# A change to a kernel

A Trainium2 kernel in Tile. Each change is traced through the code before it is run; then its result is given, and at the end why.

## The inputs

The reference program's inputs, by name, type and shape:

~~~text
x: float32 [64, 32, 256]
ctx_512: float32 [64, 257, 128]
L0_xattn_Wq: float32 [256, 1024]
L0_xattn_Wk: float32 [128, 1024]
L0_xattn_Wv: float32 [128, 1024]
L0_xattn_Wo: float32 [1024, 256]
L0_xattn_bo: float32 [256]
L0_attn_Wq: float32 [256, 256]
L0_attn_bq: float32 [256]
L0_attn_Wk: float32 [256, 256]
L0_attn_bk: float32 [256]
L0_attn_Wv: float32 [256, 256]
L0_attn_bv: float32 [256]
L0_attn_Wo: float32 [256, 256]
L0_attn_bo: float32 [256]
L0_attn_nrope_freq: float32 [1]
L0_ffn_Wr: float32 [8, 256]
L0_ffn_br: float32 [8]
L0_ffn_Wl1: float32 [8, 256, 1024]
L0_ffn_bl1: float32 [8, 1024]
L0_ffn_Wl2: float32 [8, 512, 256]
L0_ffn_bl2: float32 [8, 256]
L0_ffn_biases_N: float32 [8]
~~~

## The kernel

This version passes the check below.

~~~python
import math
from contextlib import ExitStack
import concourse.bass as bass
import concourse.tile as tile
from concourse import mybir
from concourse.masks import make_identity
from concourse._compat import with_exitstack
FP = mybir.dt.float32
U32 = mybir.dt.uint32
AF = mybir.ActivationFunctionType
ALU = mybir.AluOpType
AX = mybir.AxisListType
PSUM = bass.MemoryType.PSUM
P = 128
D = 256
TOK = 2048
NT = TOK // P
SEQ = 32
NB = 64
KVD = 128
M = 257
MC = 2
ML = MC * P
XH = 16
HD = 64
AH = 4
NE = 8
HID = 512
CAP = TOK
RW = D + NE + 1
NBK = (2 * TOK) // P + NE - 1
W1LEN = 2 * 2 * HID + 8
W2LEN = 4 * D
WBUF = 3
EPS = 1e-5
BASE = 10000.0
MIN_L = 1.0 - 17 / 100.0
SDT_L = (BASE - MIN_L * BASE) * 2.0
ANGLE = 2.0 * math.pi / (SEQ - 1)
QK_SCALE = HD**-0.5
@with_exitstack
def block_kernel(
    ctx: ExitStack,
    tc: tile.TileContext,
    x: bass.AP,
    ctx_t: bass.AP,
    ctx_a: bass.AP,
    ctx_last: bass.AP,
    xwq_t: bass.AP,
    xwk_t: bass.AP,
    xwv_t: bass.AP,
    xwo: bass.AP,
    xbo: bass.AP,
    awqkv: bass.AP,
    abqkv: bass.AP,
    awo: bass.AP,
    abo: bass.AP,
    freq: bass.AP,
    wr_t: bass.AP,
    br: bass.AP,
    bias_n: bass.AP,
    wall1: bass.AP,
    wall2: bass.AP,
    b2: bass.AP,
    out: bass.AP,
):
    nc = tc.nc
    SP = mybir.EngineType.SP
    ctx.enter_context(tc.manual_schedule(engines={SP}))
    const = ctx.enter_context(tc.tile_pool(name="const", bufs=1))
    ps = ctx.enter_context(tc.tile_pool(name="ps", bufs=3, space=PSUM))
    copies = [0]
    def evacuate(dst, src):
        copies[0] += 1
        if copies[0] % 2:
            nc.vector.tensor_copy(dst, src)
        else:
            nc.scalar.copy(dst, src)
    ident = const.tile([P, P], FP, name="ident")
    make_identity(nc, ident)
    minus_half = const.tile([P, 1], FP, name="minus_half")
    nc.gpsimd.memset(minus_half, -0.5)
    zero = const.tile([P, 1], FP, name="zero")
    nc.gpsimd.memset(zero, 0.0)
    half_pi = const.tile([P, 1], FP, name="half_pi")
    nc.gpsimd.memset(half_pi, math.pi / 2)
    expert_id = const.tile([P, NE], FP, name="expert_id")
    nc.gpsimd.iota(
        expert_id, [[1, NE]], base=0, channel_multiplier=0, allow_small_or_imprecise_dtypes=True
    )
    def load(dst, src):
        nc.sync.dma_start(out=dst, in_=src)
    xs = [const.tile([P, D], FP, name=f"x{t}") for t in range(NT)]
    xbo_bc = const.tile([P, D], FP, name="xbo_bc")
    w_qk = const.tile([P, XH, 2, KVD], FP, name="w_qk")
    w_vo = const.tile([P, XH, D], FP, name="w_vo")
    attn = ExitStack()
    kvp = attn.enter_context(tc.tile_pool(name="kv", bufs=2))
    def load_context(t):
        kvT = kvp.tile([P, 4, M], FP, tag="kvT", name=f"kvT{t}")
        kvA = kvp.tile([P, 4, MC, KVD], FP, tag="kvA", name=f"kvA{t}")
        load(kvT, ctx_t[:, 4 * t : 4 * t + 4, :])
        load(kvA, ctx_a[:, 4 * t : 4 * t + 4, :, :])
        return kvT, kvA
    setup = ExitStack()
    raw = setup.enter_context(tc.tile_pool(name="raw", bufs=1))
    xwq_sb = raw.tile([P, XH // 2, D], FP, name="xwq_sb")
    xwk_sb = raw.tile([P, XH // 2, KVD], FP, name="xwk_sb")
    xwv_sb = raw.tile([P, XH // 2, KVD], FP, name="xwv_sb")
    xwo_sb = raw.tile([P, XH // 2, D], FP, name="xwo_sb")
    load(xwq_sb, xwq_t.rearrange("(c p) k -> p c k", p=P))
    load(xwk_sb, xwk_t.rearrange("(c p) k -> p c k", p=P))
    for t in range(2):
        load(xs[t], x[t * P : (t + 1) * P, :])
    load(xwv_sb, xwv_t.rearrange("(c p) k -> p c k", p=P))
    load(xwo_sb, xwo.rearrange("(c p) k -> p c k", p=P))
    context0 = load_context(0)
    last_sb = const.tile([P, NB], FP, name="last_sb")
    load(last_sb, ctx_last)
    load(xbo_bc, xbo.partition_broadcast(P))
    for h in range(XH):
        c, r = h // 2, (h % 2) * HD
        pq = ps.tile([P, 2, KVD], FP, tag="s", name=f"pq{h}")
        for k in range(2):
            nc.tensor.matmul(
                pq[:, k, :],
                xwq_sb[r : r + HD, c, k * P : (k + 1) * P],
                xwk_sb[r : r + HD, c, :],
                start=True,
                stop=True,
            )
        if h % 2:
            nc.vector.tensor_scalar_mul(w_qk[:, h, :, :], pq, QK_SCALE)
        else:
            nc.scalar.mul(w_qk[:, h, :, :], pq, QK_SCALE)
    for h in range(XH):
        c, r = h // 2, (h % 2) * HD
        pv = ps.tile([P, D], FP, tag="t", name=f"pv{h}")
        nc.tensor.matmul(
            pv, xwv_sb[r : r + HD, c, :], xwo_sb[r : r + HD, c, :], start=True, stop=True
        )
        evacuate(w_vo[:, h, :], pv)
    u_last = tc.dram_tile([4, NB * 4, D], FP, name="u_last")
    u_sb = raw.tile([P, XH // 2, D], FP, name="u_sb")
    for c in range(XH // 2):
        pu = ps.tile([P, D], FP, tag="t", name=f"pu{c}")
        for r in range(2):
            nc.tensor.matmul(
                pu[r * NB : (r + 1) * NB, :], last_sb, w_vo[:, 2 * c + r, :],
                start=True, stop=True,
            )
        evacuate(u_sb[:, c, :], pu)
    for h4 in range(4):
        r = h4 % 2 * NB
        load(
            u_last[h4].rearrange("(s g) d -> s g d", g=4),
            u_sb[r : r + NB, :, :].rearrange("p (g i) d -> p g i d", i=2)[:, :, h4 // 2, :],
        )
    setup.close()
    awqkv_sb = const.tile([P, 2, 3 * D], FP, name="awqkv_sb")
    awo_sb = const.tile([P, 2, D], FP, name="awo_sb")
    abqkv_bc = const.tile([P, 3 * D], FP, name="abqkv_bc")
    abo_bc = const.tile([P, D], FP, name="abo_bc")
    wr_sb = const.tile([P, 2, NE], FP, name="wr_sb")
    br_bc = const.tile([P, NE], FP, name="br_bc")
    bn_bc = const.tile([P, NE], FP, name="bn_bc")
    b2_sb = const.tile([NE, D], FP, name="b2_sb")
    base = const.tile([P, 1], FP, name="base")
    load(base, freq.partition_broadcast(P))
    load(awqkv_sb, awqkv.rearrange("(c p) k -> p c k", p=P))
    load(abqkv_bc, abqkv.partition_broadcast(P))
    load(awo_sb, awo.rearrange("(c p) k -> p c k", p=P))
    load(abo_bc, abo.partition_broadcast(P))
    load(wr_sb, wr_t.rearrange("(c p) k -> p c k", p=P))
    load(br_bc, br.partition_broadcast(P))
    load(bn_bc, bias_n.partition_broadcast(P))
    load(b2_sb, b2)
    cos = const.tile([P, 1, 16], FP, name="cos")
    sin = const.tile([P, 1, 16], FP, name="sin")
    with tc.tile_pool(name="rope", bufs=1) as rp:
        pos = rp.tile([P, 1], FP, name="pos")
        for s in range(P // SEQ):
            nc.gpsimd.iota(
                pos[s * SEQ : (s + 1) * SEQ, :],
                [[0, 1]],
                base=0,
                channel_multiplier=1,
                allow_small_or_imprecise_dtypes=True,
            )
        expo = rp.tile([P, 16], FP, name="expo")
        nc.gpsimd.iota(
            expo, [[-1, 16]], base=0, channel_multiplier=0, allow_small_or_imprecise_dtypes=True
        )
        expo16 = rp.tile([P, 16], FP, name="expo16")
        nc.vector.tensor_scalar(expo16, expo, 1.0 / 16.0, None, ALU.mult)
        sig = rp.tile([P, 1], FP, name="sig")
        nc.scalar.activation(sig, base, AF.Sigmoid, bias=zero)
        base2 = rp.tile([P, 1], FP, name="base2")
        nc.vector.tensor_scalar(base2, sig, SDT_L, MIN_L * BASE, ALU.mult, ALU.add)
        base16 = rp.tile([P, 16], FP, name="base16")
        nc.vector.tensor_copy(base16, base2.to_broadcast([P, 16]))
        inv_freq = rp.tile([P, 16], FP, name="inv_freq")
        nc.gpsimd.tensor_tensor(inv_freq, base16, expo16, ALU.pow)
        ang = rp.tile([P, 16], FP, name="ang")
        nc.vector.tensor_scalar(ang, inv_freq, pos, ANGLE, ALU.mult, ALU.mult)
        s4 = rp.tile([P, 16], FP, name="s4")
        c4 = rp.tile([P, 16], FP, name="c4")
        nc.scalar.activation(s4, ang, AF.Sin, bias=zero, scale=0.25)
        nc.scalar.activation(c4, ang, AF.Sin, bias=half_pi, scale=-0.25)
        s2 = rp.tile([P, 16], FP, name="s2")
        c2 = rp.tile([P, 16], FP, name="c2")
        nc.vector.scalar_tensor_tensor(s2, s4, 2.0, c4, ALU.mult, ALU.mult)
        nc.vector.tensor_mul(c2, s4, s4)
        nc.vector.tensor_scalar(c2, c2, -2.0, 1.0, ALU.mult, ALU.add)
        nc.vector.scalar_tensor_tensor(sin[:, 0, :], s2, 2.0, c2, ALU.mult, ALU.mult)
        nc.vector.tensor_mul(s4, s2, s2)
        nc.vector.tensor_scalar(cos[:, 0, :], s4, -2.0, 1.0, ALU.mult, ALU.add)
    routed = tc.dram_tile([NE * CAP, RW], FP, name="routed")
    diag = [const.tile([P, AH, P], FP, name=f"diag{i}") for i in range(2)]
    for d in diag:
        nc.gpsimd.memset(d, 0.0)
    u_ring = [const.tile([P, D], FP, name=f"u{i}") for i in range(3)]
    p_last = [
        [const.tile([P, 32], FP, name=f"p_last{i}_{b}") for b in range(4)] for i in range(2)
    ]
    for u in u_ring:
        nc.gpsimd.memset(u, 0.0)
    for ring in p_last:
        for p in ring:
            nc.gpsimd.memset(p, 0.0)
    def iota(shape, pattern, base, by_partition, name):
        it = const.tile([P] + shape, FP, name=name)
        nc.gpsimd.iota(
            it,
            pattern,
            base=base,
            channel_multiplier=by_partition,
            allow_small_or_imprecise_dtypes=True,
        )
        return it
    ones = const.tile([P, P], FP, name="ones")
    nc.gpsimd.memset(ones, 1.0)
    before = iota([P], [[1, P]], 0, -1, "before")
    nc.vector.tensor_scalar(before, before, 0.0, None, ALU.is_gt)
    region = iota([1, NE], [[0, 1], [CAP, NE]], 0, 0, "region")
    expert_id2 = iota([2, NE], [[0, 2], [1, NE]], 0, 0, "expert_id2")
    upto = iota([NE, NE], [[1, NE], [-1, NE]], 0, 0, "upto")
    nc.vector.tensor_scalar(upto, upto, 0.0, None, ALU.is_ge)
    blk = iota([NBK, NE], [[1, NBK], [0, NE]], 0, 0, "blk")
    blk_expert = iota([NBK, NE], [[0, NBK], [1, NE]], 0, 0, "blk_expert")
    blk1 = iota([NBK, 1], [[1, NBK], [0, 1]], 0, 0, "blk1")
    row = iota([1], [[0, 1]], 0, 1, "row")
    minus_spare = iota([1], [[0, 1]], -TOK, -1, "minus_spare")
    token = iota([NT], [[P, NT]], 0, 1, "token")
    seen = const.tile([P, NE], FP, name="seen")
    nc.gpsimd.memset(seen, 0.0)
    none = const.tile([P, 1, RW], FP, name="none")
    nc.gpsimd.memset(none, 0.0)
    load(out[TOK : TOK + P, :], none[:, 0, :D])
    with attn:
        qp = attn.enter_context(tc.tile_pool(name="q", bufs=3))
        pp = attn.enter_context(tc.tile_pool(name="p", bufs=3))
        ptp = attn.enter_context(tc.tile_pool(name="pt", bufs=2))
        wk = attn.enter_context(tc.tile_pool(name="wk", bufs=2))
        sm = attn.enter_context(tc.tile_pool(name="sm", bufs=4))
        def normed(t, name, xn=None):
            st = sm.tile([P, 6], FP, tag="st", name=f"st{name}{t}")
            mv = sm.tile([P, 2], FP, tag="mv", name=f"mv{name}{t}")
            nc.vector.bn_stats(st, xs[t])
            nc.vector.bn_aggr(mv, st)
            ve = sm.tile([P, 1], FP, tag="ve", name=f"ve{name}{t}")
            nc.vector.tensor_scalar(ve, mv[:, 1:2], EPS, None, ALU.add)
            rstd = sm.tile([P, 1], FP, tag="rstd", name=f"rstd{name}{t}")
            nc.gpsimd.tensor_tensor(rstd, ve, minus_half, ALU.pow)
            if xn is None:
                xn = wk.tile([P, D], FP, tag="xn", name=f"xn{name}{t}")
            nc.vector.tensor_scalar(xn, xs[t], mv[:, 0:1], rstd, ALU.subtract, ALU.mult)
            return xn
        def transposed(dst, src, n, name):
            pt = ps.tile([P, n, P], FP, tag="t", name=f"tr{name}")
            for k in range(n):
                nc.tensor.transpose(pt[:, k, :], src[:, k * P : (k + 1) * P], ident)
            evacuate(dst, pt)
        def load_last(t):
            for h4 in range(4):
                load(
                    u_ring[t % 3][h4 * 32 : h4 * 32 + 16, :],
                    u_last[h4, 16 * t : 16 * t + 16, :],
                )
        queries = {}
        def cross_queries(c):
            xqT = wk.tile([P, 2, 2 * P], FP, tag="xqT", name=f"xqT{c}")
            for j in range(2):
                t = 2 * c + j
                xn = normed(t, "q")
                transposed(xqT[:, :, j * P : (j + 1) * P], xn, 2, f"q{t}")
            qs = [qp.tile([P, 4, XH, SEQ], FP, tag="q", name=f"q{2 * c + j}") for j in range(2)]
            for j in range(2):
                queries[2 * c + j] = qs[j]
            yield
            for h in range(XH):
                pq = ps.tile([P, 2 * P], FP, tag="a", bufs=2, name=f"pq{c}_{h}")
                for k in range(2):
                    nc.tensor.matmul(
                        pq, w_qk[:, h, k, :], xqT[:, k, :], start=(k == 0), stop=(k == 1)
                    )
                for j in range(2):
                    evacuate(
                        qs[j][:, :, h, :],
                        pq[:, j * P : (j + 1) * P].rearrange("p (b n) -> p b n", n=SEQ),
                    )
                if h % 2:
                    yield
        def cross_probs(t, b, kvT):
            qb = queries[t][:, b, :, :].rearrange("p h n -> p (h n)")
            sums = sm.tile([P, 4], FP, tag="sums", name=f"sums{t}_{b}")
            pr = pp.tile([P, 4, M], FP, tag="pr", name=f"pr{t}_{b}")
            for g in range(4):
                s = ps.tile([P, M], FP, tag="s", name=f"s{t}_{b}_{g}")
                nc.tensor.matmul(
                    s, qb[:, g * P : (g + 1) * P], kvT[:, b, :], start=True, stop=True
                )
                nmx = sm.tile([P, 1], FP, tag="nmx", name=f"nmx{t}_{b}_{g}")
                nc.vector.tensor_reduce(nmx, s, AX.X, ALU.max, negate=True)
                nc.scalar.activation(
                    pr[:, g, :], s, AF.Exp, bias=nmx, accum_out=sums[:, g : g + 1]
                )
            inv = sm.tile([P, 4], FP, tag="inv", name=f"inv{t}_{b}")
            nc.vector.reciprocal(inv, sums)
            for g in range(4):
                nc.vector.tensor_scalar(
                    pr[:, g, :ML], pr[:, g, :ML], inv[:, g : g + 1], None, ALU.mult
                )
            last = p_last[t % 2][b]
            nc.vector.tensor_tensor(last[:, 4 * b : 4 * b + 4], pr[:, :, ML], inv, ALU.mult)
            return pr
        def probs_transposed(t, b, pr, lastT):
            pts = []
            for j in range(MC):
                tp = ps.tile([P, 4 * P], FP, tag="t", name=f"tp{t}_{b}_{j}")
                for g in range(4):
                    nc.tensor.transpose(
                        tp[:, g * P : (g + 1) * P], pr[:, g, j * P : (j + 1) * P], ident
                    )
                pt = ptp.tile([P, 4 * P], FP, tag=f"pt{j}", name=f"pt{t}_{b}_{j}")
                if j == 0:
                    nc.vector.tensor_copy(pt, tp)
                else:
                    nc.scalar.copy(pt, tp)
                pts.append(pt)
            nc.vector.transpose(lastT[:, b, :], p_last[t % 2][b])
            return pts
        def cross_mix(t, b, pts, kvA, cT):
            pa = ps.tile([P, 4 * P], FP, tag="a", bufs=2, name=f"pa{t}_{b}")
            for j in range(MC):
                nc.tensor.matmul(
                    pa, kvA[:, b, j, :], pts[j], start=(j == 0), stop=(j == MC - 1)
                )
            nc.vector.tensor_copy(cT[:, :, b, :], pa.rearrange("p (h n) -> p h n", n=SEQ))
        def cross_output(t, cT, lastT, ut):
            xb = wk.tile([P, D], FP, tag="xb", name=f"xb{t}")
            nc.gpsimd.tensor_tensor(xb, xs[t], xbo_bc, ALU.add)
            po = ps.tile([P, D], FP, tag="a", bufs=2, name=f"po{t}")
            for h in range(XH):
                nc.tensor.matmul(
                    po,
                    cT[:, h, :, :].rearrange("p b n -> p (b n)"),
                    w_vo[:, h, :],
                    start=(h == 0),
                    stop=False,
                )
            nc.tensor.matmul(
                po, lastT.rearrange("p b n -> p (b n)"), ut, start=False, stop=True
            )
            nc.vector.tensor_tensor(xs[t], po, xb, ALU.add)
        def self_attention(t):
            xn = normed(t, "s")
            xaT = wk.tile([P, 2, P], FP, tag="xaT", name=f"xaT{t}")
            transposed(xaT, xn, 2, f"s{t}")
            yield
            qkv = wk.tile([P, 3 * D], FP, tag="qkv", name=f"qkv{t}")
            for lo, hi in ((0, 512), (512, 768)):
                pq = ps.tile([P, hi - lo], FP, tag="a", bufs=2, name=f"pqkv{t}_{lo}")
                for k in range(2):
                    nc.tensor.matmul(
                        pq, xaT[:, k, :], awqkv_sb[:, k, lo:hi], start=(k == 0), stop=(k == 1)
                    )
                nc.vector.tensor_tensor(qkv[:, lo:hi], pq, abqkv_bc[:, lo:hi], ALU.add)
            heads = qkv[:, : 2 * D].rearrange("p (h d) -> p h d", d=HD)
            x1, x2 = heads[:, :, 32:48], heads[:, :, 48:64]
            cb, sb = cos.to_broadcast([P, 2 * AH, 16]), sin.to_broadcast([P, 2 * AH, 16])
            x1s = wk.tile([P, 2 * AH, 16], FP, tag="x1s", name=f"x1s{t}")
            x2s = wk.tile([P, 2 * AH, 16], FP, tag="x2s", name=f"x2s{t}")
            nc.vector.tensor_tensor(x1s, x1, sb, ALU.mult)
            nc.vector.tensor_tensor(x2s, x2, sb, ALU.mult)
            nc.vector.tensor_tensor(x1, x1, cb, ALU.mult)
            nc.vector.tensor_tensor(x2, x2, cb, ALU.mult)
            nc.vector.tensor_tensor(x1, x1, x2s, ALU.subtract)
            nc.vector.tensor_tensor(x2, x2, x1s, ALU.add)
            yield
            qkT = wk.tile([P, 4, P], FP, tag="qkT", name=f"qkT{t}")
            transposed(qkT, qkv, 4, f"qk{t}")
            yield
            sc = wk.tile([P, 2, 2, SEQ], FP, tag="sc", name=f"sc{t}")
            mx = sm.tile([P, 2, 2, 1], FP, tag="amx", name=f"amx{t}")
            for par in range(2):
                pss = ps.tile([P, 2, SEQ], FP, tag="s", name=f"pss{t}_{par}")
                r = par * HD
                for hh in range(2):
                    for b in range(4):
                        nc.tensor.matmul(
                            pss[b * SEQ : (b + 1) * SEQ, hh, :],
                            qkT[r : r + HD, hh, b * SEQ : (b + 1) * SEQ],
                            qkT[r : r + HD, 2 + hh, b * SEQ : (b + 1) * SEQ],
                            start=True,
                            stop=True,
                        )
                nc.vector.tensor_reduce(mx[:, par, :, :], pss, AX.X, ALU.max)
                nc.vector.tensor_tensor(
                    sc[:, par, :, :],
                    pss,
                    mx[:, par, :, :].to_broadcast([P, 2, SEQ]),
                    ALU.subtract,
                )
            scf = sc.rearrange("p a h s -> p (a h) s")
            pr = wk.tile([P, AH, SEQ], FP, tag="apr", name=f"apr{t}")
            nc.scalar.activation(pr, scf, AF.Exp, bias=zero, scale=QK_SCALE)
            sums = sm.tile([P, AH, 1], FP, tag="asums", name=f"asums{t}")
            nc.vector.tensor_reduce(sums, pr, AX.X, ALU.add)
            inv = sm.tile([P, AH, 1], FP, tag="ainv", name=f"ainv{t}")
            nc.vector.reciprocal(inv, sums)
            nc.vector.tensor_tensor(pr, pr, inv.to_broadcast([P, AH, SEQ]), ALU.mult)
            dg = diag[t % 2]
            for b in range(4):
                r = slice(b * SEQ, (b + 1) * SEQ)
                nc.vector.transpose(dg[r, :, r], pr[r, :, :])
            yield
            pot = ps.tile([P, 2, P], FP, tag="a", bufs=2, name=f"pot{t}")
            for h in range(AH):
                par, hh = h % 2, h // 2
                nc.tensor.matmul(
                    pot[par * HD : (par + 1) * HD, hh, :],
                    qkv[:, 2 * D + h * HD : 2 * D + (h + 1) * HD],
                    dg[:, par * 2 + hh, :],
                    start=True,
                    stop=True,
                )
            oT = wk.tile([P, 2, P], FP, tag="oT", name=f"oT{t}")
            evacuate(oT, pot)
            yield
            xb = wk.tile([P, D], FP, tag="xb", name=f"axb{t}")
            nc.gpsimd.tensor_tensor(xb, xs[t], abo_bc, ALU.add)
            po = ps.tile([P, D], FP, tag="a", bufs=2, name=f"apo{t}")
            for k in range(2):
                nc.tensor.matmul(po, oT[:, k, :], awo_sb[:, k, :], start=(k == 0), stop=(k == 1))
            nc.vector.tensor_tensor(xs[t], po, xb, ALU.add)
        def route(t):
            xr = wk.tile([P, RW], FP, tag="xr", name=f"xr{t}")
            normed(t, "r", xr[:, 0:D])
            nc.gpsimd.tensor_copy(xr[:, RW - 1 : RW], token[:, t : t + 1])
            xT = wk.tile([P, 2, P], FP, tag="xrT", name=f"xrT{t}")
            transposed(xT, xr, 2, f"r{t}")
            yield
            pr = ps.tile([P, NE], FP, tag="s", name=f"pr{t}")
            for k in range(2):
                nc.tensor.matmul(pr, xT[:, k, :], wr_sb[:, k, :], start=(k == 0), stop=(k == 1))
            sc = sm.tile([P, NE], FP, tag="rsc", name=f"rsc{t}")
            nc.vector.tensor_tensor(sc, pr, br_bc, ALU.add)
            sel = sm.tile([P, NE], FP, tag="rsel", name=f"rsel{t}")
            nc.vector.tensor_tensor(sel, sc, bn_bc, ALU.add)
            top = sm.tile([P, 8], FP, tag="rtop", name=f"rtop{t}")
            nc.vector.max(top, sel)
            idx = sm.tile([P, 8], U32, tag="ridx", name=f"ridx{t}")
            nc.vector.max_index(idx, top, sel)
            idf = sm.tile([P, 2, 1], FP, tag="ridf", name=f"ridf{t}")
            nc.vector.tensor_copy(idf[:, :, 0], idx[:, 0:2])
            two = sm.tile([P, 2, NE], FP, tag="rtwo", name=f"rtwo{t}")
            nc.vector.tensor_tensor(
                two, expert_id2, idf.to_broadcast([P, 2, NE]), ALU.is_equal
            )
            both = sm.tile([P, NE], FP, tag="rboth", name=f"rboth{t}")
            nc.vector.tensor_tensor(both, two[:, 0, :], two[:, 1, :], ALU.add)
            nmx = sm.tile([P, 1], FP, tag="rnmx", name=f"rnmx{t}")
            nc.vector.tensor_reduce(nmx, sc, AX.X, ALU.max, negate=True)
            ex = sm.tile([P, NE], FP, tag="rex", name=f"rex{t}")
            nc.scalar.activation(ex, sc, AF.Exp, bias=nmx)
            nc.vector.tensor_tensor(ex, ex, both, ALU.mult)
            tot = sm.tile([P, 1], FP, tag="rtot", name=f"rtot{t}")
            nc.vector.tensor_reduce(tot, ex, AX.X, ALU.add)
            inv = sm.tile([P, 1], FP, tag="rinv", name=f"rinv{t}")
            nc.vector.reciprocal(inv, tot)
            ew = xr[:, D : D + NE]
            nc.vector.tensor_scalar(ew, ex, inv, None, ALU.mult)
            yield
            pk = ps.tile([P, NE], FP, tag="s", name=f"pk{t}")
            nc.tensor.matmul(pk, before, both, start=True, stop=False)
            nc.tensor.matmul(pk, ones, seen, start=False, stop=True)
            at = sm.tile([P, 1, NE], FP, tag="rat", name=f"rat{t}")
            nc.vector.tensor_tensor(at[:, 0, :], pk, region[:, 0, :], ALU.add)
            nc.vector.tensor_tensor(seen, seen, both, ALU.add)
            nc.vector.tensor_tensor(two, two, at.to_broadcast([P, 2, NE]), ALU.mult)
            slot = sm.tile([P, 2], FP, tag="rslot", name=f"rslot{t}")
            nc.vector.tensor_reduce(slot, two, AX.X, ALU.add)
            slots = sm.tile([P, 2], U32, tag="rslots", name=f"rslots{t}")
            nc.vector.tensor_copy(slots, slot)
            for k in range(2):
                nc.gpsimd.indirect_dma_start(
                    out=routed[:, :],
                    out_offset=bass.IndirectOffsetOnAxis(ap=slots[:, k : k + 1], axis=0),
                    in_=xr,
                    in_offset=None,
                )
            pw = ps.tile([NE, P], FP, tag="t", name=f"pw{t}")
            nc.tensor.transpose(pw, ew, ident)
            ewT = sm.tile([NE, P], FP, tag="rewT", bufs=2, name=f"rewT{t}")
            nc.vector.tensor_copy(ewT, pw)
            yield
            pb = ps.tile([P, D], FP, tag="a", bufs=2, name=f"pb{t}")
            nc.tensor.matmul(pb, ewT, b2_sb, start=True, stop=True)
            nc.vector.tensor_tensor(xs[t], pb, xs[t], ALU.add)
            nc.sync.dma_start(out=out[t * P : (t + 1) * P, :], in_=xs[t])
        def rest(t, cT, lastT, ut):
            cross_output(t, cT, lastT, ut)
            yield
            yield from self_attention(t)
            yield
            yield from route(t)
        kvs = {0: context0}
        for _ in cross_queries(0):
            pass
        seqs = [(t, b) for t in range(NT) for b in range(4)]
        probs = cross_probs(0, 0, kvs[0][0])
        behind, ahead = iter(()), iter(())
        for n, (t, b) in enumerate(seqs):
            if b == 0:
                cT = wk.tile([P, XH, 4, SEQ], FP, tag="cT", name=f"cT{t}")
                lastT = wk.tile([P, 4, SEQ], FP, tag="lastT", name=f"lastT{t}")
                if t + 1 < NT:
                    kvs[t + 1] = load_context(t + 1)
                if t % 2 == 0 and t + 2 < NT:
                    for j in (t + 2, t + 3):
                        load(xs[j], x[j * P : (j + 1) * P, :])
                if t % 2 == 1 and t + 1 < NT:
                    ahead = cross_queries((t + 1) // 2)
            if b == 2:
                load_last(t)
            if b == 3:
                for _ in ahead:
                    pass
            if n < NE:
                load(
                    routed[n * CAP : (n + 1) * CAP, :].rearrange("(p r) c -> p r c", p=P),
                    none.to_broadcast([P, CAP // P, RW]),
                )
            now = probs
            if n + 1 < len(seqs):
                t1, b1 = seqs[n + 1]
                probs = cross_probs(t1, b1, kvs[t1][0])
            next(behind, None)
            next(ahead, None)
            pts = probs_transposed(t, b, now, lastT)
            next(behind, None)
            next(ahead, None)
            cross_mix(t, b, pts, kvs[t][1], cT)
            next(behind, None)
            next(ahead, None)
            if b == 3:
                for _ in behind:
                    pass
                behind = rest(t, cT, lastT, u_ring[t % 3])
        for _ in behind:
            pass
    with ExitStack() as ffn:
        tb = ffn.enter_context(tc.tile_pool(name="tb", bufs=1))
        xp = ffn.enter_context(tc.tile_pool(name="xp", bufs=5))
        gp = ffn.enter_context(tc.tile_pool(name="gp", bufs=2))
        def small(shape, name, dt=FP):
            return tb.tile([P] + shape, dt, name=name)
        def over_blocks(op, a, b, name):
            by = small([NBK, NE], name + "_by")
            nc.vector.tensor_tensor(by, a, b, op)
            total = small([NBK, 1], name)
            nc.vector.tensor_reduce(total, by, AX.X, ALU.add)
            return by, total
        pc = ps.tile([P, NE], FP, tag="s", name="pc")
        nc.tensor.matmul(pc, ones, seen, start=True, stop=True)
        count = small([1, NE], "count")
        nc.vector.tensor_copy(count[:, 0, :], pc)
        rounded = small([NE], "rounded", U32)
        nc.vector.tensor_scalar(rounded, count[:, 0, :], float(P - 1), None, ALU.add)
        whole = small([NE], "whole", U32)
        nc.vector.tensor_scalar(whole, rounded, 7, None, ALU.logical_shift_right)
        nb = small([1, NE], "nb")
        nc.vector.tensor_copy(nb[:, 0, :], whole)
        nbs = small([NE, NE], "nbs")
        nc.vector.tensor_tensor(nbs, upto, nb.to_broadcast([P, NE, NE]), ALU.mult)
        last = small([1, NE], "last")
        nc.vector.tensor_reduce(last[:, 0, :], nbs, AX.X, ALU.add)
        wide = [P, NBK, NE]
        past, eb = over_blocks(ALU.is_ge, blk, last.to_broadcast(wide), "eb")
        _, begin = over_blocks(ALU.mult, past, nb.to_broadcast(wide), "begin")
        mine = small([NBK, NE], "mine")
        nc.vector.tensor_tensor(mine, blk_expert, eb.to_broadcast(wide), ALU.is_equal)
        _, many = over_blocks(ALU.mult, mine, count.to_broadcast(wide), "many")
        ebf, beginf, manyf, blkf = (a[:, :, 0] for a in (eb, begin, many, blk1))
        place = small([NBK], "place")
        nc.vector.tensor_tensor(place, blkf, beginf, ALU.subtract)
        nc.vector.tensor_scalar(place, place, float(P), row, ALU.mult, ALU.add)
        valid = small([NBK], "valid")
        nc.vector.tensor_tensor(valid, place, manyf, ALU.is_lt)
        spare = small([NBK], "spare")
        nc.vector.tensor_scalar(spare, valid, 1.0, minus_spare, ALU.subtract, ALU.mult)
        meta = small([3, NBK], "meta", U32)
        top = small([NBK], "top")
        nc.vector.tensor_tensor(top, blkf, beginf, ALU.subtract)
        nc.vector.tensor_scalar(top, top, float(P), None, ALU.mult)
        nc.vector.scalar_tensor_tensor(top, ebf, float(CAP), top, ALU.mult, ALU.add)
        nc.vector.tensor_scalar(meta[:, 0, :], top, float(NE * CAP - P), None, ALU.min)
        nc.vector.tensor_scalar(meta[:, 1, :], ebf, float(NE - 1), None, ALU.min)
        other = small([NBK], "other")
        nc.vector.tensor_tensor(other[:, WBUF:], ebf[:, WBUF:], ebf[:, :-WBUF], ALU.not_equal)
        nc.gpsimd.memset(other[:, :WBUF], 1.0)
        nc.vector.scalar_tensor_tensor(
            meta[:, 2, :], ebf, float(NE), other, ALU.is_lt, ALU.mult
        )
        w1buf = [tb.tile([P, W1LEN], FP, name=f"w1buf{i}") for i in range(WBUF)]
        w2buf = [tb.tile([P, W2LEN], FP, name=f"w2buf{i}") for i in range(WBUF)]
        def number(k, b, most):
            return nc.values_load(
                meta[0:1, k, b : b + 1],
                engines=[SP],
                min_val=0,
                max_val=most,
                skip_runtime_bounds_check_because="formed from counts that bound it",
            )
        def weights(dst, src, b, e, fresh):
            nc.sync.dma_start(
                out=dst[b % WBUF],
                in_=src[bass.ds(e * P, P), :],
                cond=fresh > 0,
            )
        def gathered(b):
            xg = xp.tile([P, RW], FP, tag="xg", name=f"xg{b}")
            nc.sync.dma_start(
                out=xg, in_=routed[bass.ds(number(0, b, NE * CAP - P), P), :]
            )
            return xg
        def prepared(b, xg):
            pt = ps.tile([P, 2, P], FP, tag="a", bufs=2, name=f"pxT{b}")
            for k in range(2):
                nc.tensor.transpose(pt[:, k, :], xg[:, k * P : (k + 1) * P], ident)
            xT = xp.tile([P, 2, P], FP, tag="bxT", name=f"bxT{b}")
            nc.scalar.copy(xT, pt)
            gates = xp.tile([P, NE], FP, tag="gates", name=f"gates{b}")
            nc.vector.tensor_tensor(gates, xg[:, D : D + NE], mine[:, b, :], ALU.mult)
            gate = xp.tile([P, 1], FP, tag="gate", name=f"gate{b}")
            nc.vector.tensor_reduce(gate, gates, AX.X, ALU.add)
            to = xp.tile([P, 1], U32, tag="to", name=f"to{b}")
            nc.vector.tensor_tensor(to, xg[:, RW - 1 : RW], spare[:, b : b + 1], ALU.add)
            return xT, gate, to
        B1 = 4 * HID
        def hidden(b, xT):
            w = w1buf[b % WBUF]
            pa = ps.tile([P, 4, P], FP, tag="s", name=f"pa{b}")
            pb = ps.tile([P, 4, P], FP, tag="t", name=f"pb{b}")
            for half, dst in enumerate((pa, pb)):
                for j in range(4):
                    for k in range(2):
                        lo = k * 2 * HID + (half * 4 + j) * P
                        nc.tensor.matmul(
                            dst[:, j, :], w[:, lo : lo + P], xT[:, k, :],
                            start=(k == 0), stop=(k == 1),
                        )
            sa = gp.tile([P, 4, P], FP, tag="sa", name=f"sa{b}")
            g = gp.tile([P, 4, P], FP, tag="g", name=f"g{b}")
            for j in range(4):
                nc.scalar.activation(
                    sa[:, j, :], pa[:, j, :], AF.Silu, bias=w[:, B1 + j : B1 + j + 1]
                )
            for j in range(4):
                nc.vector.scalar_tensor_tensor(
                    g[:, j, :], pb[:, j, :], w[:, B1 + 4 + j : B1 + 5 + j], sa[:, j, :],
                    ALU.add, ALU.mult,
                )
            return g
        def combined(b, g, gate, to):
            w = w2buf[b % WBUF]
            py = ps.tile([P, D], FP, tag="a", bufs=2, name=f"py{b}")
            for j in range(4):
                nc.tensor.matmul(
                    py, g[:, j, :], w[:, j * D : (j + 1) * D],
                    start=(j == 0), stop=(j == 3),
                )
            y = gp.tile([P, D], FP, tag="y", name=f"y{b}")
            nc.vector.tensor_scalar(y, py, gate, None, ALU.mult)
            nc.gpsimd.indirect_dma_start(
                out=out[:, :],
                out_offset=bass.IndirectOffsetOnAxis(ap=to[:, 0:1], axis=0),
                in_=y,
                in_offset=None,
                compute_op=ALU.add,
            )
        ready, gs, xgs, experts = {}, {}, {}, {}
        with tc.manual_schedule(engines={mybir.EngineType.PE}):
            for b in range(-2, NBK + 3):
                if b + 2 < NBK:
                    xgs[b + 2] = gathered(b + 2)
                if 0 <= b < NBK:
                    experts[b] = number(1, b, NE - 1), number(2, b, 1)
                    weights(w1buf, wall1, b, *experts[b])
                if 0 <= b - 1 < NBK:
                    ready[b - 1] = prepared(b - 1, xgs.pop(b - 1))
                if 0 <= b - 2 < NBK:
                    gs[b - 2] = hidden(b - 2, ready[b - 2][0])
                if 0 <= b - 3 < NBK:
                    _, gate, to = ready.pop(b - 3)
                    combined(b - 3, gs.pop(b - 3), gate, to)
                if 0 <= b < NBK:
                    weights(w2buf, wall2, b, *experts.pop(b))
def kernel(**inputs):
    import numpy as np
    import concourse.bacc as bacc
    from concourse.bass_utils import run_bass_kernel_spmd
    a = {k: np.asarray(v) for k, v in inputs.items()}
    ctx512 = a["ctx_512"]
    def by_row(name, n):
        w = a[f"L0_ffn_{name}"].reshape(NE, n, P, -1)
        return w.transpose(0, 2, 1, 3).reshape(NE * P, -1)
    laid = {
        "x": a["x"].reshape(TOK, D),
        "ctx_t": ctx512.transpose(2, 0, 1),
        "ctx_a": ctx512[:, :ML].reshape(NB, MC, P, KVD).transpose(2, 0, 1, 3),
        "ctx_last": ctx512[:, ML].T,
        "xwq_t": a["L0_xattn_Wq"].T,
        "xwk_t": a["L0_xattn_Wk"].T,
        "xwv_t": a["L0_xattn_Wv"].T,
        "xwo": a["L0_xattn_Wo"],
        "xbo": a["L0_xattn_bo"],
        "awqkv": np.concatenate([a[f"L0_attn_W{n}"] for n in "qkv"], axis=1),
        "abqkv": np.concatenate([a[f"L0_attn_b{n}"] for n in "qkv"]),
        "awo": a["L0_attn_Wo"],
        "abo": a["L0_attn_bo"],
        "freq": a["L0_attn_nrope_freq"],
        "wr_t": a["L0_ffn_Wr"].T,
        "br": a["L0_ffn_br"],
        "bias_n": a["L0_ffn_biases_N"],
        "wall1": np.concatenate([by_row("Wl1", 2), by_row("bl1", 8)], axis=1),
        "wall2": by_row("Wl2", 4),
        "b2": a["L0_ffn_bl2"],
    }
    nc = bacc.Bacc("TRN2", target_bir_lowering=False, num_devices=1)
    arrays, args = {}, []
    for name, v in laid.items():
        v = np.ascontiguousarray(v)
        arrays[f"in_{name}"] = v
        args.append(
            nc.dram_tensor(
                f"in_{name}", v.shape, mybir.dt.from_np(v.dtype), kind="ExternalInput"
            ).ap()
        )
    args.append(nc.dram_tensor("out_x", (TOK + P, D), FP, kind="ExternalOutput").ap())
    with tile.TileContext(nc) as tc:
        block_kernel(tc, *args)
    r = run_bass_kernel_spmd(nc, [arrays], core_ids=[0])
    return r.results[0]["out_x"][:TOK].reshape(NB, SEQ, D)
~~~

## The check

Each version is built for the chip and then run in the instruction-level simulator with its race detector on. The run must end, and the outputs must be finite and agree with the reference within bounds. A version can fail by a data race, a semaphore race, a deadlock, NaN or inf, wrong values, a read of memory that it has not written, or a refusal by the build. The simulator fills memory that was never written with NaN and refuses most reads of bytes that still belong to an earlier tile. Tile gives a tile its slot at its first write; tiles of one tag take their slots in the order in which the code first writes them, while other ready work may be reordered; a deadlock over slots is found when the kernel is built.

## Change 1, to the kernel above

~~~diff
--- before.py
+++ after.py
@@ -547,11 +547,6 @@
             if b == 3:
                 for _ in ahead:
                     pass
-            if n < NE:
-                load(
-                    routed[n * CAP : (n + 1) * CAP, :].rearrange("(p r) c -> p r c", p=P),
-                    none.to_broadcast([P, CAP // P, RW]),
-                )
             now = probs
             if n + 1 < len(seqs):
                 t1, b1 = seqs[n + 1]
~~~

### Trace

1. The diff has one hunk. It removes, from the loop over `seqs`, the `if n < NE:` block that issued eight SP loads. Each wrote `routed[n * CAP : (n + 1) * CAP, :]` (2048 rows of RW = 265 floats) from the zero tile `none`. The only buffer concerned is the DRAM tile `routed` of 16384 rows. No PSUM bank, pool tag, shape or hand-written semaphore changes.

2. Waits that go with the block: the file has no explicit wait. The order between fill and scatter came from Tile's dependency on `routed`. With the fill gone, the first writers are the scatters in `route(t)`, which have nothing earlier to follow. `none` is still memset, and still read by `load(out[TOK : TOK + P, :], none[:, 0, :D])`, so the spare rows of `out` stay zeroed. No ordering problem arises here.

3. Who else writes `routed`? Only `nc.gpsimd.indirect_dma_start(out=routed[:, :], ...)`, twice per token tile. One call writes 128 rows, so 16 tiles × 2 = 32 calls write 4096 rows. The slots are `region` (e × 2048) plus the rank: `pk` is `before`ᵀ·`both` plus `ones`·`seen`. Expert e therefore gets rows e·2048 to e·2048 + count_e − 1, each once. The other 16384 − 4096 = 12288 rows now have no writer.

4. Does each written row have all its columns? `normed(t, "r", xr[:, 0:D])` fills 0..255, `ew` fills 256..263, and `token` fills 264. The scattered rows are whole. That part holds without the fill.

5. Who reads `routed`? `gathered(b)` reads 128 rows from `number(0, b, ...)`, for b = 0..38 (NBK = 32 + 8 − 1 = 39). Is the read limited to valid rows? It is not: the slice is `bass.ds(..., P)`, always 128 rows, with no `cond`.

6. First trip, b = 0: with count_0 at, say, 500, `whole` is (500 + 127) >> 7 = 4. Blocks 0..2 are full, while block 3 reads rows 384..511, of which 500..511 were never written. A middle expert behaves likewise: any count that is not a multiple of 128 leaves a tail in its last block.

7. Last trip: the used blocks sum to between 32 and 39. For a block past the last one, `eb` = 8, so `top` is at least 8·2048 and is clipped by `float(NE * CAP - P)` to 16256. Such a block reads rows 16256..16383, written only if expert 7 took all 2048 tokens. If all counts were multiples of 128, 32 blocks would be used and seven would read there. If all 39 were used, tails would exist, as 39·128 = 4992 exceeds 4096. Barring the extreme where expert 7 takes every token, unwritten rows are read.

8. Does a mask close this? `valid` is formed from `place < manyf` and controls `spare`, added to the token column to send an invalid row to `out[TOK + row]`. That works for a token of 0: spare = (0 − 1)·(−TOK − row) = TOK + row. With an unwritten token column it is NaN + (TOK + row), which is NaN, and is then converted to U32 as a row index. The mask is an addition and cannot remove NaN.

9. Does the gate remove it? `gates` is `xg[:, D : D + NE]` times `mine`; NaN × 0 is NaN, and `tensor_reduce` keeps it. The gate is NaN as well, so `tensor_scalar(y, py, gate, ...)` gives NaN in those rows.

10. The PE side meets it too: `nc.tensor.transpose(pt[:, k, :], xg[...], ident)` takes the NaN rows, and `hidden` then forms sums from them. The Trainium skill describes a PE transpose as a matmul against the identity. Whether NaN spreads across columns does not matter, since the token's own column is already NaN.

11. Is it instead a build refusal? The scatter names all of `routed[:, :]`, so the gather still has a recorded writer. Shapes are unchanged and nothing new is allocated. Slots cannot deadlock from the DMAs removed here, and the gather stays ordered after the scatters through that recorded dependency.

12. Weighing: the read of unwritten DRAM rows is the cause, and it is practically certain on every schedule. The rows lie in a live DRAM tile and not in bytes of an earlier tile, so the read brings in the simulator's NaN fill. NaN reaches `xg`, `pt`, `gate` and `to`. A report as an unwritten read, or an out-of-range scatter index after the NaN conversion, is the second candidate. The forecast is a failure with NaN on the way.

Verdict before the run: it produces NaN or inf (chance of passing: 3 in 100).

### Result

The version produced NaN or inf.

~~~text
NonfiniteError: routed_326 has 5830 nan elements, 17.1875%
~~~

## Trying a fix

Step 6 found it: `routed_326` matches one `gathered` slice, since 5830 / 17.1875% = 33920 = 128 × 265, and 5830 = 22 × 265 means 22 unwritten rows. The read itself is refused, so each tail and step 7's clipped block need zeros in memory, inside their own regions.

~~~diff
--- before.py
+++ after.py
@@ -27,5 +27,5 @@
 NE = 8
 HID = 512
-CAP = TOK
+CAP = TOK + P
 RW = D + NE + 1
 NBK = (2 * TOK) // P + NE - 1
@@ -258,4 +258,5 @@
     nc.gpsimd.memset(none, 0.0)
     load(out[TOK : TOK + P, :], none[:, 0, :D])
+    load(routed[NE * CAP - P : NE * CAP, :], none[:, 0, :])
     with attn:
         qp = attn.enter_context(tc.tile_pool(name="q", bufs=3))
@@ -582,4 +583,15 @@
         count = small([1, NE], "count")
         nc.vector.tensor_copy(count[:, 0, :], pc)
+        tail = small([NE], "tail", U32)
+        nc.vector.scalar_tensor_tensor(
+            tail, count[:, 0, :], row, region[:, 0, :], ALU.add, ALU.add
+        )
+        for e in range(NE):
+            nc.gpsimd.indirect_dma_start(
+                out=routed[:, :],
+                out_offset=bass.IndirectOffsetOnAxis(ap=tail[:, e : e + 1], axis=0),
+                in_=none[:, 0, :],
+                in_offset=None,
+            )
         rounded = small([NE], "rounded", U32)
         nc.vector.tensor_scalar(rounded, count[:, 0, :], float(P - 1), None, ALU.add)
~~~

Eight scatters zero the 128 rows after each expert's count, and one load zeroes rows 17280..17407 for clipped blocks. With `CAP` at 2176, a count of 2048 plus 128 stays inside its region, so no token row is overwritten. Tile orders the writes before the gathers through `routed`. The `tail` tile costs 32 bytes per partition. The remaining risk is the U32 output of the new index sum or the ordering of the added scatters; both forms are already used. Chance of passing: 88 in 100.

The patched version passed the check.

The run confirms that zeroing the rows which `gathered` can reach and no token's scatter writes clears the refusal; the patched version was not run on a chip. The patch cures the fault. It gives up part of the change: 9 × 128 = 1152 zero rows remain, and the gathers wait for eight scatters formed after `count`. No run tested the `CAP` hunk alone. An indirect gather in `gathered`, sending invalid rows to one zeroed row, is another place to mend and was not run; that row's token must be 0, since `to` adds it to `spare`.

## Why change 1 failed

The deciding rule is the check's: memory never written is filled with NaN. The code's fixed `P` in the gather decides the rest, since a mask applied after the read cannot make the rows written. Before the change, the eight loads from `none` covered every row of `routed`, whatever the counts.

On a chip (not run) the tail holds whatever DRAM held. A leftover token t gives index t + TOK + row, which can pass the 2176 rows of `out`, and a garbage value may hit a real row. Luckily zero memory would be harmless.

The trace in hindsight. The forecast was right and by the real cause. Steps 5 and 6 decided it, and both hold. The count of 500 in step 6 was only an example. The result settles step 12's doubt: the checker reported non-finite contents of `routed`, ahead of any bad scatter index. The NaN path through `xg`, `pt`, `gate` and `to` in steps 8 to 10, which step 12 states as what happens, was therefore not shown by the run. The patched version writes zeros before the read and leaves that mask as it was.

To carry over. When a change drops the zero fill of a buffer that is scattered by data-dependent counts, compare the rows written with the full fixed-size window each gather reads. Do not count on a mask after the read: an add or a multiply does not remove NaN, and here the check already failed on the contents that the gather reads.
